# A change to a kernel

A Trainium2 kernel in raw Bass. Each change is traced through the code before it is run; then its result is given, and at the end why.

## The inputs

From the reference program:

~~~python
kernel_name = 'mk_cond_resid_d4_seqx_r2_b9a6c9'
~~~

The reference program's inputs, by name, type and shape:

~~~text
x: float32 [128, 128, 2048]
cond_128: float32 [128, 128]
fside_S_0: float32 [128]
L0_cond_weight: float32 [128, 32, 9]
L0_cond_c_weight: float32 [128, 128]
L1_cond_W0: float32 [128, 128]
L1_cond_b0: float32 [128]
L1_cond_W1: float32 [128, 128]
L1_cond_b1: float32 [128]
L1_cond_W2: float32 [128, 8]
L1_cond_b2: float32 [8]
L1_cond_weight: float32 [8, 128, 128, 1]
L1_cond_bias_k: float32 [8, 128]
L2_cond_W0: float32 [128, 128]
L2_cond_b0: float32 [128]
L2_cond_W1: float32 [128, 128]
L2_cond_b1: float32 [128]
L2_cond_W2: float32 [128, 8]
L2_cond_b2: float32 [8]
L2_cond_weight: float32 [8, 128, 128, 1]
L2_cond_bias_k: float32 [8, 128]
L3_cond_weight: float32 [128, 32, 9]
L3_cond_c_weight: float32 [128, 128]
~~~

## The kernel

This version passes the check below. Lines that stand in the diff are not repeated here, as marked.

~~~python
import concourse.bass as bass
from concourse import mybir
from contextlib import ExitStack
def cond_resid_kernel(nc: bass.Bass, a, out):
    f32, f32r = mybir.dt.float32, mybir.dt.float32r
    ALU, ACT, AX = mybir.AluOpType, mybir.ActivationFunctionType, mybir.AxisListType
    B, C, L = a["x"].shape
    GROUP = a["W0"].shape[0]
    TAPS = a["W0"].shape[1] // C
# ... lines 10 to 53 stand in the diff
        m_pair = sb("m_pair", [C, 2, C], f32r)
        m_saved = nc.dram_tensor("m_saved", [ODD, C, 2, C], f32).ap()
# ... lines 56 to 72 stand in the diff
        total = [sb(f"total{l}", [B, 1]) for l in range(2)]
# ... lines 74 to 94 stand in the diff
        small_loaded = sem("small_operands_loaded")
# ... lines 96 to 108 stand in the diff
        h2_ready = sem("hidden2_in_sbuf")
        score_done = sem("scores_in_psum")
        top_ready = sem("score_maximum_negated")
        exp_ready = sem("exponentials_ready")
        share_ready = sem("one_over_their_sum")
        att_ready = sem("attention_ready")
        diag_ready = sem("attention_on_diagonal")
        att_t_done = sem("attention_transposed_in_psum")
        att_t_ready = sem("attention_transposed_in_sbuf")
        mix_done = sem("mix_half_in_psum")
        mix_copied = sem("mix_half_in_sbuf")
        bias_l_done = sem("layer_bias_in_psum")
# ... lines 121 to 144 stand in the diff
        m_done = sem("middle_matrix_in_psum")
        m_ready = sem("middle_matrix_in_sbuf")
# ... lines 147 to 166 stand in the diff
        def halves(tile, half):
            return tile[:, half * PH // 2:(half + 1) * PH // 2, :]
        block = ctx.enter_context(nc.Block())
# ... lines 170 to 182 stand in the diff
            def spread_m(b, slot):
                sp.wait_ge(m_stored, DMA * (b + 1))
                for q in range(PH):
# ... lines 186 to 303 stand in the diff
                act.dma_start(expert[l][:, :, :], a[f"e{l}"].rearrange("k r c -> r k c")
                              ).then_inc(experts_loaded, DMA)
            act.wait_ge(small_loaded, DMA)
            for l in range(2):
# ... lines 308 to 314 stand in the diff
                                     ).then_inc(h2_ready, 1)
            for l in range(2):
                act.wait_ge(top_ready, l + 1)
                nc.scalar.activation(att[l][:, :], early[2 + l][0:B, 0:K], ACT.Exp, bias=top[l][:, :],
                                     accum_out=total[l][:, :]).then_inc(exp_ready, 1)
            for l in range(2):
                for n in range(2):
                    act.wait_ge(mix_done, 2 * l + n + 1)
                    nc.scalar.copy(mix[l][:, :, :].rearrange("p b k -> p (b k)")[:, n * N:(n + 1) * N],
                                   early[2 + n]).then_inc(mix_copied, 1)
            act.wait_ge(bias_l_done, 2)
# ... lines 326 to 385 stand in the diff
                        if k == 0:
                            wait(dve, m_done, b)
                        else:
                            dve.wait_ge(mix_ready[l], K * b + k)
                        nc.vector.scalar_tensor_tensor(mixed[l][:, :], expert[l][:, k, :],
                                                       mix[l][:, b, k:k + 1],
                                                       ident[:, :] if k == 0 else mixed[l][:, :],
# ... lines 393 to 453 stand in the diff
                for h in range(2):
                    ks = slice(h * K // 2, (h + 1) * K // 2)
                    nc.vector.tensor_tensor(vec_part[:, :, ks], mix[l][:, :, ks],
# ... lines 457 to 463 stand in the diff
                nc.vector.tensor_tensor(to[:, :], to[:, :], bias_l[:, l, :], ALU.add
                                        ).then_inc(vec_summed, 1)
# ... lines 466 to 549 stand in the diff
                for g in range(G):
                    for part, x in ((0, x1_hi), (0, x1_lo), (1, x1_hi)):
                        for q in range(PH):
                            mm = nc.tensor.matmul(tile[:, q, :], m_rows[rows_of(q), slot, g, part, :],
# ... lines 554 to 567 stand in the diff
                nc.tensor.matmul(early[l][:, 0:B], w0[l][:, :], cond_t[:, :], start=True, stop=True
                                 ).then_inc(h1_done, 1)
            for l in range(2):
                nc.tensor.matmul(early[2 + l][:, 0:B], cw[l][:, :], cond_t[:, :], start=True, stop=True
                                 ).then_inc(ctx_done, 1)
            for l in range(2):
                pe.wait_ge(h1_ready, l + 1)
                nc.tensor.matmul(early[l][:, 0:B], w1[l][:, :], h1[l][:, :], start=True, stop=True
                                 ).then_inc(h2_done, 1)
            pe.wait_ge(ident_ready, 1)
            pe.wait_ge(rows_loaded, 2 * DMA)
            pe.wait_ge(ctx_ready, 2)
            for l in range(2):
                pe.wait_ge(h2_ready, l + 1)
# ... lines 582 to 593 stand in the diff
                                    ).then_inc(att_t_done, 1)
            pe.wait_ge(exp_ready, 2)
            for l in range(2):
                pe.wait_ge(diag_ready, l + 1)
# ... lines 598 to 606 stand in the diff
                                 start=True, stop=True).then_inc(bias_l_done, 1)
            def expert_vectors(l):
                w, vector = ((expert_t, bias1), (expert[1], carried))[l]
                for k in range(K):
                    mm = nc.tensor.matmul(vec_ps[:, k // (K // 2), k % (K // 2) * B:][:, 0:B],
                                          w[:, k, :], vector[:, :], start=True, stop=True)
                mm.then_inc(vec_done, 1)
            pe.wait_ge(bias4_all, 1)
            pe.wait_ge(bias_l_ready, 1)
            pe.wait_ge(expert_t_loaded, DMA)
            expert_vectors(0)
            pe.wait_ge(mix_copied, 4)
            middle_matrix(0, banks[1])
            middle(0, 0, banks[0])
# ... lines 621 to 646 stand in the diff
    from concourse.bass_utils import run_bass_kernel_spmd
    def grouped(w):
        out_c, in_c, k = w.shape
        return w.reshape(out_c // in_c, in_c, in_c, k).transpose(2, 3, 0, 1).reshape(in_c, -1)
    v = {n: np.asarray(x) for n, x in inputs.items()}
    laid = {
        "x": v["x"],
        "W0": grouped(v["L0_cond_weight"]), "W1": grouped(v["L3_cond_weight"]),
        "e0": v["L1_cond_weight"][..., 0], "e1": v["L2_cond_weight"][..., 0].transpose(0, 2, 1),
        "e0_t": v["L1_cond_weight"][..., 0].transpose(0, 2, 1),
    }
    middle = [f"L{l + 1}_cond_" for l in range(2)]
    laid["small"] = np.concatenate(
        [v["cond_128"].T, v["fside_S_0"][:, None], *(v[n + "W0"] for n in middle),
         *(v[n + "W1"] for n in middle), v["L0_cond_c_weight"].T, v["L3_cond_c_weight"].T,
         *(v[n + "W2"] for n in middle), *(v[n + "b0"][:, None] for n in middle),
         *(v[n + "b1"][:, None] for n in middle)], axis=1)
    laid["b2"] = np.stack([v[n + "b2"] for n in middle])[None]
    laid["bias_k"] = np.stack([v[n + "bias_k"] for n in middle], axis=1)
    nc = bacc.Bacc("TRN2", target_bir_lowering=False, num_devices=1)
    arrays, args = {}, {}
    for name, x in laid.items():
        x = np.ascontiguousarray(x)
        arrays[f"in_{name}"] = x
        args[name] = nc.dram_tensor(f"in_{name}", x.shape, mybir.dt.from_np(x.dtype),
                                    kind="ExternalInput").ap()
    out = nc.dram_tensor("out", v["x"].shape, mybir.dt.from_np(v["x"].dtype),
                         kind="ExternalOutput").ap()
    cond_resid_kernel(nc, args, out)
    return run_bass_kernel_spmd(nc, [arrays], core_ids=[0]).results[0]["out"]
~~~

## The check

Each version is built for the chip and then run in the instruction-level simulator with its race detector on. The run must end, and the outputs must be finite and agree with the reference within bounds. A version can fail by a data race, a semaphore race, a deadlock, NaN or inf, wrong values, a read of memory that it has not written, or a refusal by the build. The simulator fills memory that was never written with NaN and refuses most reads of bytes that still belong to an earlier tile.

## Change 1, to the kernel above

~~~diff
--- before.py
+++ after.py
@@ -10,44 +10,26 @@
     G = C // GROUP
     PH = C // GROUP
     N = L // PH
-    BLK = (PH + TAPS - 1) // PH
-    HALO = BLK // 2
-    STRIPS = PH * BLK
+    EDGE = TAPS // 2
     K = a["e0"].shape[0]
     DMA = 16
     ODD = 2
-    out_rows = out.rearrange("b (g c) l -> b c g l", g=G)
-    def of_group(g):
-        return slice(g, G * (GROUP - 1) + g + 1, G)
     def rows_of(n):
         return slice(GROUP * n, GROUP * (n + 1))
-    def by_channel(columns):
-        return columns.rearrange("p (g c) -> p c g", g=G)
     ctx = ExitStack()
     with ctx:
         def sb(name, shape, dt=f32):
             return ctx.enter_context(nc.sbuf_tensor(name, shape, dt))
         def sem(name):
             return ctx.enter_context(nc.semaphore(name))
-        x_in = sb("x_in", [C, ODD, L])
-        x_hi = sb("x_hi", [C, PH // 2, N + 2 * HALO, 2], f32r)
-        x_lo = sb("x_lo", [C, PH // 2, N + 2 * HALO, 2], f32r)
+        x_in = sb("x_in", [C, ODD, L + 2 * EDGE])
         x1_hi = sb("x1_hi", [C, G, N], f32r)
         x1_lo = sb("x1_lo", [C, G, N], f32r)
-        x3_ch = sb("x3_ch", [C, PH, N])
-        x3_ph = sb("x3_ph", [C, G, N])
-        x3_hi = sb("x3_hi", [C, G, N + 2 * HALO], f32r)
-        x3_lo = sb("x3_lo", [C, G, N + 2 * HALO], f32r)
-        x4_ph = sb("x4_ph", [C, G, N])
-        x4_ch = sb("x4_ch", [C, PH, N])
-        x_out = sb("x_out", [C, ODD, L])
-        taps0 = sb("taps0", [C, TAPS, GROUP])
-        w0_hi = sb("w0_hi", [C, STRIPS, PH, GROUP], f32r)
-        w0_lo = sb("w0_lo", [C, STRIPS, PH, GROUP], f32r)
-        band = x_out[:, 1, 0:STRIPS * C].rearrange("r (j g o) -> r j g o", j=STRIPS, g=G)
-        w1_hi = sb("w1_hi", [C, BLK, G, C], f32r)
-        w1_lo = sb("w1_lo", [C, BLK, G, C], f32r)
+        x3 = sb("x3", [C, L + 2 * EDGE])
+        x4 = sb("x4", [C, ODD, G, N])
+        taps = [sb(f"taps{l}", [C, TAPS, G, GROUP]) for l in range(2)]
         expert = [sb(f"expert{l}", [C, K, C]) for l in range(2)]
+        expert_t = sb("expert_t", [C, K, C])
         mix = [sb(f"mix{l}", [C, B, K]) for l in range(2)]
         mixed = [sb(f"mixed{l}", [C, C]) for l in range(2)]
         m_t = sb("m_t", [C, C])
@@ -56,17 +38,18 @@
         m_rows = sb("m_rows", [C, ODD, G, 2, C], f32r)
         bias1 = sb("bias1", [C, B])
         bias_l = sb("bias_l", [C, 2, B])
-        bias4 = sb("bias4", [C, B])
         bias4_ch = sb("bias4_ch", [C, B])
+        bias4_g = sb("bias4_g", [C, G, B])
+        bias4 = sb("bias4", [C, G, B])
         bias3 = sb("bias3", [C, B])
-        bias3_ch = sb("bias3_ch", [C, B])
         carried = sb("carried", [C, B])
-        bias3_now = sb("bias3_now", [C, 1])
-        bias4_now = sb("bias4_now", [C, 1])
+        bias3_now = sb("bias3_now", [C, ODD])
+        bias4_now = sb("bias4_now", [C, ODD, G])
         ident = sb("ident", [C, C])
         ones = sb("ones", [C, C])
-        turn = sb("turn", [C, C])
         in_rank = sb("in_rank", [C, GROUP])
+        in_group = sb("in_group", [C, G])
+        spread = sb("spread", [C, PH, GROUP])
         b2 = sb("b2", [1, 2, K])
         bias_k = sb("bias_k", [K, 2, C])
         top = [sb(f"top{l}", [B, 1]) for l in range(2)]
@@ -74,21 +57,16 @@
         share = [sb(f"share{l}", [B, 1]) for l in range(2)]
         att = [sb(f"att{l}", [B, K]) for l in range(2)]
         att_t = sb("att_t", [K, 2, B])
-        att_diag = [t[0:B, :, :].rearrange("p g n -> p (g n)")[:, 0:B * K] for t in (x4_ph, x4_ch)]
-        expert_t = x3_ph[:, :, :].rearrange("p g n -> p (g n)")[:, 0:K * C].rearrange(
-            "p (k c) -> p k c", k=K)
-        vec_part = x3_ch[:, :, :].rearrange("p q n -> p (q n)")[:, 0:B * K].rearrange(
-            "p (b k) -> p b k", k=K)
-        spare = x3_ph[:, G // 2:, :].rearrange("p g n -> p (g n)")
-        small = spare[:, 0:a["small"].shape[1]]
+        att_diag = [sb(f"att_diag{l}", [B, B, K]) for l in range(2)]
+        vec_part = sb("vec_part", [C, B, K])
+        small = sb("small", list(a["small"].shape))
         columns = iter(range(small.shape[1]))
         def take(width):
             first = [next(columns) for _ in range(width)][0]
             return small[:, first:first + width]
         cond_t, side = take(B), take(1)
         w0, w1, cw, w2, b0, b1 = ([take(width) for l in range(2)] for width in (C, C, C, K, 1, 1))
-        spare = x3_ch[:, PH // 2:, :].rearrange("p q n -> p (q n)")
-        h1, h2 = ([spare[:, (2 * n + l) * B:(2 * n + l + 1) * B] for l in range(2)] for n in range(2))
+        h1, h2 = ([sb(f"h{n}_{l}", [C, B]) for l in range(2)] for n in (1, 2))
         banks = [ctx.enter_context(nc.psum_tensor(f"banks{n}", [C, PH, N], f32)) for n in range(2)]
         early = [banks[1][:, n, :] for n in range(PH)]
         vec_ps = banks[1][:, 0:2, 0:K // 2 * B]
@@ -96,13 +74,11 @@
         rows_loaded = sem("b2_and_bias_k_loaded")
         experts_loaded = sem("experts_loaded")
         expert_t_loaded = sem("transposed_experts_loaded")
-        taps0_loaded = sem("conv1_taps_loaded")
-        taps1_placed = sem("conv4_taps_placed")
-        zeroed = sem("ident_ones_halos_filled")
-        strips_zeroed = sem("conv1_weights_zeroed")
+        taps_loaded = [sem(f"taps{l}_loaded") for l in range(2)]
+        zeroed = sem("ident_ones_edges_filled")
         ident_ready = sem("identity_ready")
-        rank_ready = sem("row_in_group_mask_ready")
-        turn_ready = sem("channel_order_matrix_ready")
+        masks_ready = sem("rank_group_and_spread_masks_ready")
+        taps_ready = sem("taps_with_residual")
         h1_done = sem("hidden1_in_psum")
         h1_ready = sem("hidden1_in_sbuf")
         h2_done = sem("hidden2_in_psum")
@@ -121,24 +97,14 @@
         bias_l_ready = sem("layer_bias_in_sbuf")
         ctx_done = sem("context_in_psum")
         ctx_ready = sem("context_bias_in_sbuf")
-        bias4_done = sem("bias4_by_row_in_psum")
-        bias4_all = sem("bias4_by_row_in_sbuf")
+        bias4_g_ready = sem("bias4_by_group_ready")
+        bias4_done = sem("bias4_by_segment_row_in_psum")
+        bias4_all = sem("bias4_by_segment_row_in_sbuf")
         vec_done = sem("expert_vectors_in_psum")
         vec_weighted = sem("expert_vectors_weighted")
         vec_summed = sem("expert_vectors_summed")
-        bias3_done = sem("x3_bias_by_row_in_psum")
-        bias3_all = sem("x3_bias_by_row_in_sbuf")
-        taps0_ready = sem("conv1_taps_with_residual")
-        w0_hi_ready = sem("conv1_weights_high")
-        w0_lo_ready = sem("conv1_weights_low")
-        band_zeroed = sem("band_zeroed")
-        band_ready = sem("band_with_residual")
-        w1_hi_ready = sem("conv4_weights_high")
-        w1_lo_ready = sem("conv4_weights_low")
         x_loaded = [sem(f"x_loaded{n}") for n in range(ODD)]
-        x_hi_ready = sem("x_high_ready")
-        x_lo_ready = sem("x_low_ready")
-        conv1_done = sem("conv1_group_done")
+        conv1_done = sem("conv1_done")
         x1_high = sem("x1_half_high_ready")
         x1_split = sem("x1_half_split")
         mix_ready = [sem(f"mixed_matrix{l}_term_added") for l in range(2)]
@@ -147,20 +113,15 @@
         m_high = sem("middle_matrix_high_ready")
         m_split = sem("middle_matrix_split")
         m_stored = sem("middle_matrix_in_dram")
-        m_spread = sem("middle_matrix_spread_to_phase_rows")
+        m_spread = sem("middle_matrix_spread_to_segment_rows")
         bias3_ready = sem("x3_bias_ready")
-        mid_done = sem("middle_phase_done")
+        mid_done = sem("middle_done")
         x3_ready = sem("x3_half_evacuated")
-        x3_moved = [sem(f"x3_group{g}_moved_to_phase_rows") for g in range(G)]
-        x3_high = sem("x3_group_high_ready")
-        x3_split = sem("x3_group_split")
-        bias4_ready = sem("bias4_ready")
-        conv4_done = sem("conv4_group_done")
+        bias4_ready = sem("x4_bias_ready")
+        conv4_done = sem("conv4_done")
         x4_ready = sem("x4_half_evacuated")
-        x4_moved = sem("x4_moved_to_channel_rows")
-        x_joined = sem("x_out_half_joined")
         x_stored = [sem(f"x_stored{n}") for n in range(ODD)]
-        ALL_ZEROED = 2 + 4 * 2
+        ALL_ZEROED = 2 + 2 * ODD + 2
         def wait(eng, s, value):
             if not (isinstance(value, int) and value <= 0):
                 eng.wait_ge(s, value)
@@ -170,13 +131,8 @@
         @block.sync
         def _(sp):
             def load(b, slot):
-                wait(sp, x_lo_ready, b - 1)
-                sp.dma_start(x_in[:, slot, :], a["x"][b, :, :]).then_inc(x_loaded[slot], DMA)
-            def move_x3(b):
-                sp.wait_ge(x3_ready, 2 * b + 2)
-                for g in range(G):
-                    sp.dma_start(x3_ph[:, g, :], x3_ch[of_group(g), :, :]
-                                 ).then_inc(x3_moved[g], DMA)
+                wait(sp, conv1_done, b - 1)
+                sp.dma_start(x_in[:, slot, EDGE:L + EDGE], a["x"][b, :, :]).then_inc(x_loaded[slot], DMA)
             def save_m(b, slot):
                 sp.wait_ge(m_split, b + 1)
                 sp.dma_start(m_saved[slot, :, :, :], m_pair[:, :, :].bitcast(f32)).then_inc(m_stored, DMA)
@@ -186,118 +142,82 @@
                     sp.dma_start(m_rows[rows_of(q), slot, :, :, :].bitcast(f32),
                                  m_saved[slot, :, :, :].rearrange("(g c) t o -> c g t o", g=G)
                                  ).then_inc(m_spread, DMA)
-            def move_x4(b, half):
-                sp.wait_ge(x4_ready, 2 * b + half + 1)
-                for g in range(half * G // 2, (half + 1) * G // 2):
-                    sp.dma_start(x4_ch[of_group(g), :, :], x4_ph[:, g, :]
-                                 ).then_inc(x4_moved, DMA)
             def store(b, slot):
-                sp.wait_ge(x_joined, 2 * b + 2)
-                sp.dma_start(out_rows[b, :, :, :], x_out[:, slot, :]).then_inc(x_stored[slot], DMA)
-            def step(b, slot, first=False, load_next=True, last=False):
-                if not (first and slot == 0):
-                    move_x3(b - 1)
-                if load_next:
-                    load(b + 2, slot)
-                if not first:
+                sp.wait_ge(x4_ready, 2 * b + 2)
+                rows = out[b, :, :].rearrange("(g o) (p n) -> p o g n", g=G, p=PH)
+                for p in range(PH):
+                    sp.dma_start(rows[p], x4[rows_of(p), slot, :, :]).then_inc(x_stored[slot], DMA)
+            def step(b, slot, early=B, load_next=True, last=False):
+                if early >= 2:
                     store(b - 2, slot)
                 if not last:
                     save_m(b + 1, 1 - slot)
-                if not (first and slot == 0):
-                    move_x4(b - 1, 0)
+                if load_next:
+                    load(b + 2, slot)
                 if not last:
                     spread_m(b + 1, 1 - slot)
-                if not (first and slot == 0):
-                    move_x4(b - 1, 1)
             load(0, 0)
-            taps = a["W0"].rearrange("c (k g o) -> c k g o", k=TAPS, g=G)
-            for g in range(G):
-                sp.dma_start(taps0[rows_of(g), :, :], taps[:, :, g, :]).then_inc(taps0_loaded, DMA)
-            sp.dma_start(expert_t, a["e0_t"].rearrange("k r c -> r k c")).then_inc(expert_t_loaded, DMA)
-            load(1, 1)
-            sp.wait_ge(band_zeroed, 1)
-            taps = a["W1"].rearrange("c (k g o) -> c k g o", k=TAPS, g=G)
-            for p in range(PH):
-                rows, first = slice(p, PH * (GROUP - 1) + p + 1, PH), PH - 1 - p
-                sp.dma_start(band[rows, first:first + TAPS, :, :], taps).then_inc(taps1_placed, DMA)
+            for l in range(2):
+                for g in range(G):
+                    sp.dma_start(taps[l][rows_of(g), :, :, :],
+                                 a[f"W{l}"].rearrange("c (k g o) -> c k g o", k=TAPS, g=G)
+                                 ).then_inc(taps_loaded[l], DMA)
+                if l == 0:
+                    sp.dma_start(expert_t[:, :, :], a["e0_t"].rearrange("k r c -> r k c")
+                                 ).then_inc(expert_t_loaded, DMA)
+                    load(1, 1)
             save_m(0, 0)
             spread_m(0, 0)
             for b in range(ODD):
-                step(b, b, first=True)
+                step(b, b, early=b)
             with sp.Fori(1, B // ODD - 1) as i:
                 for odd in range(ODD):
                     step(ODD * i + odd, odd)
             for b in range(B - ODD, B):
                 step(b, b % ODD, load_next=False, last=(b == B - 1))
-            move_x3(B - 1)
-            store(B - 2, 0)
-            for half in range(2):
-                move_x4(B - 1, half)
-            store(B - 1, 1)
+            for b in range(B - ODD, B):
+                store(b, b % ODD)
             for slot in range(ODD):
-                sp.wait_ge(x_stored[slot], DMA * B // ODD)
+                sp.wait_ge(x_stored[slot], DMA * PH * B // ODD)
         @block.gpsimd
         def _(pool):
             pool.memset(ident[:, :], 0.0).then_inc(zeroed, 1)
             pool.memset(ones[:, :], 1.0).then_inc(zeroed, 1)
-            for h in (x_hi, x_lo):
-                for edge in (h[:, :, 0:HALO, :], h[:, :, N + HALO:N + 2 * HALO, :]):
-                    pool.memset(edge.bitcast(f32), 0.0).then_inc(zeroed, 1)
-            for h in (x3_hi, x3_lo):
-                for edge in (h[:, :, 0:HALO], h[:, :, N + HALO:N + 2 * HALO]):
-                    pool.memset(edge.bitcast(f32), 0.0).then_inc(zeroed, 1)
+            for row in (x_in[:, 0, :], x_in[:, 1, :], x3[:, :]):
+                for edge in (row[:, 0:EDGE], row[:, L + EDGE:L + 2 * EDGE]):
+                    pool.memset(edge, 0.0).then_inc(zeroed, 1)
             pool.wait_ge(zeroed, ALL_ZEROED)
             pool.affine_select(out=ident[:, :], in_=ident[:, :], compare_op=ALU.not_equal, fill=1.0,
                                base=0, pattern=[[-1, C]], channel_multiplier=1
                                ).then_inc(ident_ready, 1)
-            for w in (w0_hi, w0_lo):
-                pool.memset(w[:, :, :, :].bitcast(f32), 0.0).then_inc(strips_zeroed, 1)
-            pool.memset(band[:, :, :, :], 0.0).then_inc(band_zeroed, 1)
         @block.scalar
         def _(act):
-            def high_x(b, slot, turn):
-                act.wait_ge(x_loaded[slot], DMA * (turn + 1))
-                wait(act, conv1_done, G * b)
-                nc.scalar.copy(x_hi[:, :, HALO:N + HALO, :],
-                               x_in[:, slot, :].rearrange("c (n h i) -> c h n i", h=PH // 2, i=2)
-                               ).then_inc(x_hi_ready, 1)
-            def high_x1(b, tile, half):
-                if half == 0:
-                    wait(act, mid_done, PH * b)
-                act.wait_ge(conv1_done, G * b + (half + 1) * G // 2)
-                nc.scalar.copy(halves(x1_hi, half), halves(tile, half)).then_inc(x1_high, 1)
-            def join(b, slot, turn, half):
-                if half == 0:
-                    act.wait_ge(x4_moved, DMA * G * (b + 1))
-                    wait(act, x_stored[slot], DMA * turn)
-                    act.wait_ge(bias4_ready, b + 1)
-                nc.scalar.activation(halves(x_out[:, slot, :].rearrange("c (n p) -> c p n", p=PH), half),
-                                     halves(x4_ch, half), ACT.Identity, bias=bias4_now[:, :]
-                                     ).then_inc(x_joined, 1)
-            def evacuate_x4(b, tile, half):
-                if half == 0:
-                    wait(act, x4_moved, DMA * G * b)
-                act.wait_ge(conv4_done, G * b + (half + 1) * G // 2)
-                nc.scalar.copy(halves(x4_ph, half), halves(tile, half)).then_inc(x4_ready, 1)
-            def evacuate_x3(b, tile):
+            def high_x1(b, tile):
+                act.wait_ge(conv1_done, b + 1)
+                for half in range(2):
+                    nc.scalar.copy(halves(x1_hi, half), halves(tile, half)).then_inc(x1_high, 1)
+            def evacuate_x4(b, slot, turn, tile):
+                wait(act, x_stored[slot], DMA * PH * turn)
+                act.wait_ge(bias4_ready, b + 1)
+                act.wait_ge(conv4_done, b + 1)
+                for g in range(G // 2):
+                    done = nc.scalar.activation(x4[:, slot, g, :], tile[:, g, :], ACT.Identity,
+                                                bias=bias4_now[:, slot, g:g + 1])
+                done.then_inc(x4_ready, 1)
+            def evacuate_x3(b, slot, tile):
                 act.wait_ge(bias3_ready, b + 1)
-                act.wait_ge(mid_done, PH * (b + 1))
+                act.wait_ge(mid_done, b + 1)
                 for half in range(2):
-                    nc.scalar.activation(halves(x3_ch, half), halves(tile, half), ACT.Identity,
-                                         bias=bias3_now[:, :]).then_inc(x3_ready, 1)
-            def step(b, slot, turn, first=False, last=False):
-                if not first:
-                    for half in range(2):
-                        join(b - 2, slot, turn - 1, half)
-                for half in range(2):
-                    high_x1(b, banks[slot], half)
-                if not last:
-                    high_x(b + 1, 1 - slot, turn + slot)
-                if not (first and slot == 0):
-                    for half in range(2):
-                        evacuate_x4(b - 1, banks[1 - slot], half)
-                evacuate_x3(b, banks[slot])
-            act.dma_start(small, a["small"]).then_inc(small_loaded, DMA)
+                    columns = x3[:, EDGE:L + EDGE].rearrange("c (p n) -> c p n", p=PH)
+                    nc.scalar.activation(halves(columns, half), halves(tile, half), ACT.Identity,
+                                         bias=bias3_now[:, slot:slot + 1]).then_inc(x3_ready, 1)
+            def step(b, slot, turn, early=B):
+                if early >= 1:
+                    evacuate_x3(b - 1, 1 - slot, banks[1 - slot])
+                high_x1(b, banks[slot])
+                if early >= 1:
+                    evacuate_x4(b - 1, 1 - slot, turn - 1 + slot, banks[1 - slot])
+            act.dma_start(small[:, :], a["small"]).then_inc(small_loaded, DMA)
             act.dma_start(b2[:, :, :], a["b2"]).then_inc(rows_loaded, DMA)
             act.dma_start(bias_k[:, :, :], a["bias_k"]).then_inc(rows_loaded, DMA)
             for l in range(2):
@@ -308,7 +228,6 @@
                 act.wait_ge(h1_done, l + 1)
                 nc.scalar.activation(h1[l][:, :], early[l][:, 0:B], ACT.Gelu, bias=b0[l][:, :]
                                      ).then_inc(h1_ready, 1)
-            high_x(0, 0, 0)
             for l in range(2):
                 act.wait_ge(h2_done, l + 1)
                 nc.scalar.activation(h2[l][:, :], early[l][:, 0:B], ACT.Gelu, bias=b1[l][:, :]
@@ -326,60 +245,71 @@
             nc.scalar.copy(bias_l[:, :, :].rearrange("p l b -> p (l b)"), early[1][:, 2 * B:4 * B]
                            ).then_inc(bias_l_ready, 1)
             act.wait_ge(bias4_done, 1)
-            nc.scalar.copy(bias4_ch[:, :], early[0][:, 0:B]).then_inc(bias4_all, 1)
+            nc.scalar.copy(bias4[:, :, :].rearrange("p g b -> p (g b)"), early[0]).then_inc(bias4_all, 1)
             for b in range(2 * ODD):
-                step(b, b % ODD, b // ODD, first=(b < ODD))
-            with act.Fori(2, B // ODD - 1) as i:
+                step(b, b % ODD, b // ODD, early=b)
+            with act.Fori(2, B // ODD) as i:
                 for odd in range(ODD):
                     step(ODD * i + odd, odd, i)
-            for b in range(B - ODD, B):
-                step(b, b % ODD, b // ODD, last=(b == B - 1))
-            for half in range(2):
-                join(B - 2, 0, B // ODD - 1, half)
-            for half in range(2):
-                evacuate_x4(B - 1, banks[0], half)
-            for half in range(2):
-                join(B - 1, 1, B // ODD - 1, half)
+            evacuate_x3(B - 1, 1, banks[1])
+            evacuate_x4(B - 1, 1, B // ODD - 1, banks[1])
         @block.vector
         def _(dve):
             dve.wait_ge(ident_ready, 1)
             nc.vector.tensor_reduce(in_rank[:, :], ident[:, :].rearrange("p (g c) -> p c g", g=G),
-                                    AX.X, ALU.add).then_inc(rank_ready, 1)
-            nc.vector.tensor_copy(turn[:, :].rearrange("p (c g) -> p c g", g=G), by_channel(ident[:, :])
-                                  ).then_inc(turn_ready, 1)
+                                    AX.X, ALU.add).then_inc(masks_ready, 1)
+            nc.vector.tensor_reduce(in_group[:, :], ident[:, :].rearrange("p (g c) -> p g c", g=G),
+                                    AX.X, ALU.add).then_inc(masks_ready, 1)
+            dve.wait_ge(masks_ready, 2)
+            nc.vector.tensor_copy(spread[:, :, :], in_rank[:, :].unsqueeze(1).broadcast_to([C, PH, GROUP])
+                                  ).then_inc(masks_ready, 1)
+            def add_residual(l):
+                dve.wait_ge(taps_loaded[l], DMA * G)
+                centre = taps[l][:, EDGE, :, :]
+                nc.vector.tensor_tensor(centre, centre,
+                                        in_rank[:, :].unsqueeze(1).broadcast_to([C, G, GROUP]), ALU.add
+                                        ).then_inc(taps_ready, 1)
+            add_residual(0)
             dve.wait_ge(small_loaded, DMA)
-            for l, to in enumerate((bias1, bias4)):
+            for l, to in enumerate((bias1, bias4_ch)):
                 dve.wait_ge(ctx_done, l + 1)
                 nc.vector.tensor_scalar(to[:, :], early[2 + l][:, 0:B], side[:, :], None, ALU.add
                                         ).then_inc(ctx_ready, 1)
-            dve.wait_ge(taps0_loaded, DMA * G)
-            dve.wait_ge(rank_ready, 1)
-            nc.vector.tensor_tensor(taps0[:, TAPS // 2, :], taps0[:, TAPS // 2, :], in_rank[:, :], ALU.add
-                                    ).then_inc(taps0_ready, 1)
-            dve.wait_ge(taps0_ready, 1)
-            dve.wait_ge(strips_zeroed, 2)
-            for p in range(PH):
-                nc.vector.tensor_copy(w0_hi[:, p:p + TAPS, p, :], taps0[:, :, :]).then_inc(w0_hi_ready, 1)
+            dve.wait_ge(ctx_ready, 2)
+            nc.vector.tensor_tensor(bias4_g[:, :, :], bias4_ch[:, :].unsqueeze(1).broadcast_to([C, G, B]),
+                                    in_group[:, :].unsqueeze(2).broadcast_to([C, G, B]), ALU.mult
+                                    ).then_inc(bias4_g_ready, 1)
             for l in range(2):
                 dve.wait_ge(score_done, l + 1)
                 nc.vector.tensor_reduce(top[l][:, :], early[2 + l][0:B, 0:K], AX.X, ALU.max, negate=True
                                         ).then_inc(top_ready, 1)
-            for p in range(PH):
-                dve.wait_ge(w0_hi_ready, p + 1)
-                nc.vector.tensor_tensor(w0_lo[:, p:p + TAPS, p, :], taps0[:, :, :],
-                                        w0_hi[:, p:p + TAPS, p, :].bitcast(f32), ALU.subtract
-                                        ).then_inc(w0_lo_ready, 1)
-            def low_x(b, slot):
-                dve.wait_ge(x_hi_ready, b + 1)
-                nc.vector.tensor_tensor(x_lo[:, :, HALO:N + HALO, :],
-                                        x_in[:, slot, :].rearrange("c (n h i) -> c h n i", h=PH // 2, i=2),
-                                        x_hi[:, :, HALO:N + HALO, :].bitcast(f32), ALU.subtract
-                                        ).then_inc(x_lo_ready, 1)
-            def low_x1(b, tile, half):
-                dve.wait_ge(x1_high, 2 * b + half + 1)
-                nc.vector.tensor_tensor(halves(x1_lo, half), halves(tile, half),
-                                        halves(x1_hi, half).bitcast(f32), ALU.subtract
-                                        ).then_inc(x1_split, 1)
+            for l in range(2):
+                dve.wait_ge(exp_ready, l + 1)
+                nc.vector.reciprocal(share[l][:, :], total[l][:, :]).then_inc(share_ready, 1)
+                dve.wait_ge(share_ready, l + 1)
+                nc.vector.tensor_scalar(att[l][:, :], att[l][:, :], share[l][:, :], None, ALU.mult
+                                        ).then_inc(att_ready, 1)
+                dve.wait_ge(att_ready, l + 1)
+                nc.vector.tensor_tensor(att_diag[l][:, :, :],
+                                        att[l][:, :].unsqueeze(1).broadcast_to([B, B, K]),
+                                        ident[0:B, 0:B].unsqueeze(2).broadcast_to([B, B, K]), ALU.mult
+                                        ).then_inc(diag_ready, 1)
+            dve.wait_ge(att_t_done, 2)
+            nc.vector.tensor_copy(att_t[:, :, :].rearrange("k l b -> k (l b)"), early[1][0:K, 0:2 * B]
+                                  ).then_inc(att_t_ready, 1)
+            def low_x1(b, tile):
+                for half in range(2):
+                    dve.wait_ge(x1_high, 2 * b + half + 1)
+                    nc.vector.tensor_tensor(halves(x1_lo, half), halves(tile, half),
+                                            halves(x1_hi, half).bitcast(f32), ALU.subtract
+                                            ).then_inc(x1_split, 1)
+            def evacuate_x4(b, slot, turn, tile):
+                wait(dve, x_stored[slot], DMA * PH * turn)
+                dve.wait_ge(bias4_ready, b + 1)
+                dve.wait_ge(conv4_done, b + 1)
+                nc.vector.tensor_tensor(halves(x4[:, slot, :, :], 1), halves(tile, 1),
+                                        bias4_now[:, slot, G // 2:].unsqueeze(2).broadcast_to(
+                                            [C, G // 2, N]), ALU.add).then_inc(x4_ready, 1)
             def mix_experts(b):
                 for k in range(K):
                     for l in range(2):
@@ -393,61 +323,29 @@
                                                        ALU.mult, ALU.add).then_inc(mix_ready[l], 1)
             def split_m(b, tile):
                 dve.wait_ge(m_done, b + 1)
-                nc.vector.tensor_copy(m_t[:, :].rearrange("p (c g) -> p c g", g=G),
-                                      by_channel(tile[:, PH - 1, 0:C])).then_inc(m_ready, 1)
+                nc.vector.tensor_copy(m_t[:, :], tile[:, PH - 1, 0:C]).then_inc(m_ready, 1)
                 wait(dve, m_stored, DMA * b)
                 dve.wait_ge(m_ready, b + 1)
                 nc.vector.tensor_copy(m_pair[:, 0, :], m_t[:, :]).then_inc(m_high, 1)
                 dve.wait_ge(m_high, b + 1)
                 nc.vector.tensor_tensor(m_pair[:, 1, :], m_t[:, :], m_pair[:, 0, :].bitcast(f32),
                                         ALU.subtract).then_inc(m_split, 1)
-            def split_x3(b):
-                for g in range(G + 1):
-                    if g < G:
-                        dve.wait_ge(x3_moved[g], DMA * (b + 1))
-                        nc.vector.tensor_copy(x3_hi[:, g, HALO:N + HALO], x3_ph[:, g, :]
-                                              ).then_inc(x3_high, 1)
-                    if g >= 1:
-                        dve.wait_ge(x3_high, G * b + g)
-                        nc.vector.tensor_tensor(x3_lo[:, g - 1, HALO:N + HALO], x3_ph[:, g - 1, :],
-                                                x3_hi[:, g - 1, HALO:N + HALO].bitcast(f32),
-                                                ALU.subtract).then_inc(x3_split, 1)
-            def set_bias3(b):
-                wait(dve, x3_ready, 2 * b)
-                nc.vector.tensor_scalar(bias3_now[:, :], bias3_ch[:, bass.ds(b, 1)], 0.0, None, ALU.add
-                                        ).then_inc(bias3_ready, 1)
-            def set_bias4(b):
-                wait(dve, x_joined, 2 * b)
-                nc.vector.tensor_scalar(bias4_now[:, :], bias4_ch[:, bass.ds(b, 1)], 0.0, None, ALU.add
-                                        ).then_inc(bias4_ready, 1)
-            def step(b, slot, first=False, load_next=True, last=False):
-                if not (first and slot == 0):
-                    split_x3(b - 1)
-                set_bias3(b)
-                if not first:
-                    set_bias4(b - 2)
-                for half in range(2):
-                    low_x1(b, banks[slot], half)
+            def set_biases(b, slot):
+                wait(dve, x3_ready, 2 * (b - 1))
+                nc.vector.tensor_scalar(bias3_now[:, slot:slot + 1], bias3[:, bass.ds(b, 1)], 0.0, None,
+                                        ALU.add).then_inc(bias3_ready, 1)
+                wait(dve, x4_ready, 2 * (b - 1))
+                nc.vector.tensor_scalar(bias4_now[:, slot, :], bias4[:, :, b], 0.0, None,
+                                        ALU.add).then_inc(bias4_ready, 1)
+            def step(b, slot, turn, early=B, mix_next=True, last=False):
+                set_biases(b, slot)
                 if not last:
                     split_m(b + 1, banks[1 - slot])
-                    low_x(b + 1, 1 - slot)
-                if load_next:
+                if mix_next:
                     mix_experts(b + 2)
-            low_x(0, 0)
-            for l in range(2):
-                dve.wait_ge(exp_ready, l + 1)
-                nc.vector.reciprocal(share[l][:, :], total[l][:, :]).then_inc(share_ready, 1)
-                dve.wait_ge(share_ready, l + 1)
-                nc.vector.tensor_scalar(att[l][:, :], att[l][:, :], share[l][:, :], None, ALU.mult
-                                        ).then_inc(att_ready, 1)
-                dve.wait_ge(att_ready, l + 1)
-                nc.vector.tensor_tensor(att_diag[l].rearrange("p (b k) -> p b k", k=K),
-                                        att[l][:, :].unsqueeze(1).broadcast_to([B, B, K]),
-                                        ident[0:B, 0:B].unsqueeze(2).broadcast_to([B, B, K]), ALU.mult
-                                        ).then_inc(diag_ready, 1)
-            dve.wait_ge(att_t_done, 2)
-            nc.vector.tensor_copy(att_t[:, :, :].rearrange("k l b -> k (l b)"), early[1][0:K, 0:2 * B]
-                                  ).then_inc(att_t_ready, 1)
+                low_x1(b, banks[slot])
+                if early >= 1:
+                    evacuate_x4(b - 1, 1 - slot, turn - 1 + slot, banks[1 - slot])
             def carry_bias(l):
                 of, to = ((bias1, carried), (carried, bias3))[l]
                 dve.wait_ge(vec_done, l + 1)
@@ -457,7 +355,7 @@
                                             vec_ps[:, h, :].rearrange("p (k b) -> p b k", b=B),
                                             ALU.mult).then_inc(vec_weighted, 1)
                 dve.wait_ge(vec_weighted, 2 * l + 2)
-                nc.vector.tensor_reduce(to[:, :], vec_part, AX.X, ALU.add).then_inc(vec_summed, 1)
+                nc.vector.tensor_reduce(to[:, :], vec_part[:, :, :], AX.X, ALU.add).then_inc(vec_summed, 1)
                 dve.wait_ge(vec_summed, 3 * l + 1)
                 nc.vector.tensor_tensor(to[:, :], to[:, :], of[:, :], ALU.add).then_inc(vec_summed, 1)
                 dve.wait_ge(vec_summed, 3 * l + 2)
@@ -466,84 +364,41 @@
             dve.wait_ge(experts_loaded, 2 * DMA)
             dve.wait_ge(mix_copied, 4)
             mix_experts(0)
-            for half in range(2):
-                low_x1(0, banks[0], half)
+            low_x1(0, banks[0])
             split_m(0, banks[1])
             dve.wait_ge(bias_l_ready, 1)
             carry_bias(0)
             mix_experts(1)
             carry_bias(1)
-            dve.wait_ge(bias3_done, 1)
-            nc.vector.tensor_copy(bias3_ch[:, :], early[2][:, 0:B]).then_inc(bias3_all, 1)
-            dve.wait_ge(bias3_all, 1)
-            set_bias3(0)
+            dve.wait_ge(vec_summed, 6)
+            dve.wait_ge(bias4_all, 1)
+            set_biases(0, 0)
             split_m(1, banks[1])
-            low_x(1, 1)
             mix_experts(2)
-            dve.wait_ge(taps1_placed, DMA * PH)
-            for q in range(PH):
-                column = band[:, PH * HALO + PH - 1 - q, :, :]
-                same = ident[:, :].rearrange("r (o q) -> r q o", q=PH)[:, q, :]
-                nc.vector.tensor_tensor(column, column, same.unsqueeze(1).broadcast_to([C, G, GROUP]),
-                                        ALU.add).then_inc(band_ready, 1)
-            def columns_of(q):
-                return (band[:, PH - 1 - q:PH * (BLK - 1) + PH - q:PH, :, :],
-                        *(w[:, :, :, :].rearrange("r m g (o q) -> r q m g o", q=PH)[:, q]
-                          for w in (w1_hi, w1_lo)))
-            dve.wait_ge(band_ready, PH)
-            for q in range(PH):
-                whole, high, _ = columns_of(q)
-                nc.vector.tensor_copy(high, whole).then_inc(w1_hi_ready, 1)
-            for q in range(PH):
-                whole, high, low = columns_of(q)
-                dve.wait_ge(w1_hi_ready, q + 1)
-                nc.vector.tensor_tensor(low, whole, high.bitcast(f32), ALU.subtract
-                                        ).then_inc(w1_lo_ready, 1)
-            dve.wait_ge(bias4_all, 1)
+            add_residual(1)
             for b in range(1, 2 * ODD):
-                step(b, b % ODD, first=(b < ODD))
+                step(b, b % ODD, b // ODD, early=b)
             with dve.Fori(2, B // ODD - 1) as i:
                 for odd in range(ODD):
-                    step(ODD * i + odd, odd)
+                    step(ODD * i + odd, odd, i)
             for b in range(B - ODD, B):
-                step(b, b % ODD, load_next=False, last=(b == B - 1))
-            split_x3(B - 1)
-            set_bias4(B - 2)
-            set_bias4(B - 1)
+                step(b, b % ODD, b // ODD, mix_next=False, last=(b == B - 1))
+            evacuate_x4(B - 1, 1, B // ODD - 1, banks[1])
         @block.tensor
         def _(pe):
-            def conv1_strips(b, tile, strips):
-                for d in strips:
-                    shift, q = d // PH, d % PH
-                    for w, x in ((w0_hi, x_hi), (w0_hi, x_lo), (w0_lo, x_hi)):
+            def conv_taps(l, row, tile, which):
+                for t in which:
+                    for p in range(PH):
                         for g in range(G):
-                            mm = nc.tensor.matmul(
-                                tile[:, g, :], w[rows_of(g), d, :, :].rearrange("c q o -> c (q o)"),
-                                x[rows_of(g), q // 2, shift:shift + N, q % 2],
-                                start=(d == 0 and x is x_hi and w is w0_hi),
-                                stop=(d == STRIPS - 1 and w is w0_lo))
-                            if d == STRIPS - 1 and w is w0_lo:
-                                mm.then_inc(conv1_done, 1)
-            def conv1(b, tile):
-                pe.wait_ge(x_lo_ready, b + 1)
-                wait(pe, x4_ready, 2 * (b - 1))
-                conv1_strips(b, tile, range(STRIPS))
+                            mm = nc.tensor.matmul(tile[rows_of(p), g, :], taps[l][rows_of(g), t, g, :],
+                                                  row[rows_of(g), N * p + t:N * p + t + N],
+                                                  start=(t == 0), stop=(t == TAPS - 1))
+                return mm
             def middle_matrix(b, tile):
                 pe.wait_ge(mix_ready[0], K * (b + 1))
                 pe.wait_ge(mix_ready[1], K * (b + 1))
                 nc.tensor.matmul(tile[:, PH - 1, 0:C], mixed[0][:, :], mixed[1][:, :], start=True,
                                  stop=True).then_inc(m_done, 1)
-            def conv4(b, tile, m_aside):
-                for g in range(G):
-                    pe.wait_ge(x3_split, G * b + g + 1)
-                    if g == G - 1 and m_aside:
-                        pe.wait_ge(m_ready, b + 3)
-                    for m in range(BLK):
-                        for w, x in ((w1_hi, x3_hi), (w1_hi, x3_lo), (w1_lo, x3_hi)):
-                            mm = nc.tensor.matmul(tile[:, g, :], w[:, m, g, :], x[:, g, m:m + N],
-                                                  start=(m == 0 and x is x3_hi and w is w1_hi),
-                                                  stop=(m == BLK - 1 and w is w1_lo))
-                    mm.then_inc(conv4_done, 1)
             def middle(b, slot, tile):
                 pe.wait_ge(m_spread, DMA * G * (b + 1))
                 pe.wait_ge(x1_split, 2 * b + 2)
@@ -554,14 +409,25 @@
                                                   x[rows_of(q), g, :],
                                                   start=(g == 0 and part == 0 and x is x1_hi),
                                                   stop=(g == G - 1 and part == 1))
-                            if g == G - 1 and part == 1:
-                                mm.then_inc(mid_done, 1)
-            def step(b, slot, last=False):
-                conv1(b, banks[slot])
+                mm.then_inc(mid_done, 1)
+            FIRST = range(0, 4)
+            REST = range(4, TAPS)
+            def step(b, slot, turn, last=False):
+                loaded, evacuated = DMA * (turn + 1), 2 * (b - 1)
+                if not isinstance(b, int):
+                    loaded, evacuated = pe.to_reg(loaded), pe.to_reg(evacuated)
+                pe.wait_ge(taps_ready, 1)
+                pe.wait_ge(x_loaded[slot], loaded)
+                wait(pe, x4_ready, evacuated)
+                conv_taps(0, x_in[:, slot, :], banks[slot], FIRST)
+                pe.wait_ge(x3_ready, 2 * b)
                 if not last:
-                    pe.wait_ge(x3_ready, 2 * b)
                     middle_matrix(b + 1, banks[1 - slot])
-                conv4(b - 1, banks[1 - slot], not last)
+                conv_taps(0, x_in[:, slot, :], banks[slot], REST).then_inc(conv1_done, 1)
+                pe.wait_ge(taps_ready, 2)
+                if not last:
+                    pe.wait_ge(m_ready, b + 2)
+                conv_taps(1, x3, banks[1 - slot], range(TAPS)).then_inc(conv4_done, 1)
                 middle(b, slot, banks[slot])
             pe.wait_ge(small_loaded, DMA)
             for l in range(2):
@@ -582,12 +448,14 @@
                 nc.tensor.matmul(early[2 + l][0:B, 0:K], h2[l][:, :], w2[l][:, :], start=True, stop=False)
                 nc.tensor.matmul(early[2 + l][0:B, 0:K], ones[0:1, 0:B], b2[:, l, :], start=False,
                                  stop=True).then_inc(score_done, 1)
-            pe.wait_ge(turn_ready, 1)
-            nc.tensor.matmul(early[0][:, 0:B], turn[:, :], bias4[:, :], start=True, stop=True
+            pe.wait_ge(bias4_g_ready, 1)
+            pe.wait_ge(masks_ready, 3)
+            nc.tensor.matmul(early[0], spread[:, :, :].rearrange("c p o -> c (p o)"),
+                             bias4_g[:, :, :].rearrange("c g b -> c (g b)"), start=True, stop=True
                              ).then_inc(bias4_done, 1)
-            pe.wait_ge(w0_lo_ready, PH)
-            pe.wait_ge(x_lo_ready, 1)
-            conv1_strips(0, banks[0], range(0, STRIPS // 2))
+            pe.wait_ge(taps_ready, 1)
+            pe.wait_ge(x_loaded[0], DMA)
+            conv_taps(0, x_in[:, 0, :], banks[0], FIRST)
             pe.wait_ge(att_ready, 2)
             for l in range(2):
                 nc.tensor.transpose(early[1][0:K, l * B:(l + 1) * B], att[l][:, :], ident[0:B, 0:B]
@@ -598,9 +466,10 @@
                 for n in range(2):
                     if l == 1:
                         pe.wait_ge(mix_copied, n + 1)
-                    nc.tensor.matmul(early[2 + n], ones[0:B, :], att_diag[l][:, n * N:(n + 1) * N],
+                    nc.tensor.matmul(early[2 + n], ones[0:B, :],
+                                     att_diag[l][:, :, :].rearrange("p b k -> p (b k)")[:, n * N:(n + 1) * N],
                                      start=True, stop=True).then_inc(mix_done, 1)
-            conv1_strips(0, banks[0], range(STRIPS // 2, STRIPS))
+            conv_taps(0, x_in[:, 0, :], banks[0], REST).then_inc(conv1_done, 1)
             pe.wait_ge(att_t_ready, 1)
             for l in range(2):
                 nc.tensor.matmul(early[1][:, (2 + l) * B:(3 + l) * B], bias_k[:, l, :], att_t[:, l, :],
@@ -621,26 +490,20 @@
             pe.wait_ge(vec_summed, 3)
             pe.wait_ge(experts_loaded, 2 * DMA)
             expert_vectors(1)
-            pe.wait_ge(vec_summed, 6)
-            nc.tensor.matmul(early[2][:, 0:B], turn[:, :], bias3[:, :], start=True, stop=True
-                             ).then_inc(bias3_done, 1)
             pe.wait_ge(m_ready, 1)
             middle_matrix(1, banks[1])
-            pe.wait_ge(x_lo_ready, 2)
-            pe.wait_ge(bias3_all, 1)
+            pe.wait_ge(vec_summed, 6)
             pe.wait_ge(m_ready, 2)
-            conv1_strips(1, banks[1], range(STRIPS))
-            pe.wait_ge(x3_ready, 2)
-            middle_matrix(2, banks[0])
-            pe.wait_ge(w1_lo_ready, PH)
-            conv4(0, banks[0], True)
-            middle(1, 1, banks[1])
+            for b in range(1, ODD):
+                step(b, b % ODD, b // ODD)
             with pe.Fori(1, B // ODD - 1) as i:
                 for odd in range(ODD):
-                    step(ODD * i + odd, odd)
+                    step(ODD * i + odd, odd, i)
             for b in range(B - ODD, B):
-                step(b, b % ODD, last=(b == B - 1))
-            conv4(B - 1, banks[0], False)
+                step(b, b % ODD, b // ODD, last=(b == B - 1))
+            pe.wait_ge(taps_ready, 2)
+            pe.wait_ge(x3_ready, 2 * B)
+            conv_taps(1, x3, banks[1], range(TAPS)).then_inc(conv4_done, 1)
 def kernel(**inputs):
     import numpy as np
     import concourse.bacc as bacc
~~~

### Trace

1. The hunks in order.
- Shapes and buffers: x_in and x3 gain `EDGE` columns. Phase-row buffers and weight splits go. `x4`, `taps`, `expert_t`, `small`, `h1`/`h2`, `att_diag`, `vec_part` become own tensors.
- Masks `in_group`, `spread` come in; `turn` goes. `bias3_now`/`bias4_now` get two slots.
- Semaphores: `taps_ready`, `masks_ready`, `bias4_g_ready` are new. `conv1_done`, `mid_done`, `conv4_done` now count once per element.
- SP: x3/x4 moves go; store is `PH` DMAs; step order is store, save_m, load, spread_m.
- Pool: zeroes edges.
- ACT: copies x1, evacuates x3 and the first half of x4.
- DVE: masks, residual, biases, second half of x4.
- PE: `conv_taps` in fp32 replaces strips and bands; new waits and a new tail.

2. Shapes. The copy of `bias4` from all of `early[0]` needs G·B = N, and mix needs B·K = 2N. If C=128, GROUP=32, G=PH=4, K=8, B=128, N=512, each `[:, n, :]` is one 2 KiB bank and `banks` fill all eight. Large buffers (x_in 16 KiB, x1 16, x3 8, x4 16, taps 9, m_rows 8, experts 12, mix 8, att_diag 8) stay far below the limit.

3. Does `conv_taps` clash in PSUM? Output is `tile[rows_of(p), g, :]`, weights `taps[l][rows_of(g), ...]`: row tile g always goes to bank g, and column tile p to quadrant p. The Trainium skill on PSUM forbids different row tiles in one bank and quadrant at once; here none share. `start=(t == 0)` clears per bank and quadrant, so each (p, g) group is separate. `middle` uses row tile q into bank q. Closed.

4. Values. Residual: `in_rank` puts 1 at output o = own rank, on the centre tap. Rows after conv1 are (p, o), bank g. `m_rows` takes `(g c) t o -> c g t o`, and middle yields natural channels in bank q for segment q, which is how x3's `(p n)` view is laid. The store view `(g o) (p n) -> p o g n` inverts conv4's layout. `bias4` sums `spread` times `bias4_g` over c, leaving the one channel g·GROUP+o. Consistent.

5. First reads. `ALL_ZEROED` = 2 + 2·2 + 2 = 8; increments are ident, ones and 3 rows × 2 edges = 8. PE waits `ident_ready`, which follows, before the first conv. `add_residual(0)` reads `in_rank` after `masks_ready` 2. `spread` is covered by `masks_ready` 3 on PE, `bias4` by `bias4_all` before `set_biases(0, 0)`, and `bias3` by `vec_summed` 6.

6. Is x_in overwritten early? `load(b+2)` waits `conv1_done` b+1, so conv1(b) is over. PE waits `x_loaded[slot]` at 16·(turn+1). For b=2, turn 1: 32. Closed.

7. Is x3, now single, overwritten early? ACT writes x3(b) after `mid_done` b+1. On PE, conv4(b-1) is issued before middle(b), and the skill's tensor engine page says matmuls complete in program order. Closed. x1_hi: `high_x1(b)` follows `evacuate_x3(b-1)`, which waits `mid_done` b. x1_lo follows through `x1_high`.

8. m_rows: `spread_m(b+1)` rewrites what middle(b-1) read. `load(b+2)` before it waits `conv1_done` b+1, later than that middle. At b=B-2 no load runs, but `save_m(B-1)` waits `m_split` B, whose matrix product is in PE step B-2, after middle(B-3). Closed.

9. Bank reuse in PE step b. conv1(b) waits `x4_ready` 2(b-1); `middle_matrix(b+1)` waits `x3_ready` 2b; conv4(b-1) waits `m_ready` b+2; middle(b) waits `x1_split` 2b+2. ACT and DVE halves of x4 and x1 are on different banks at any time. At b=1 banks[1] is freed by `mix_copied` 4, `bias4_all`, `vec_summed` 6 and `m_ready` 2.

10. Deadlock? At a middle b, DVE waits `m_done` b+2, PE needs `x3_ready` 2b, ACT needs `bias3_ready` b and `mid_done` b, both from trip b-1. The next `x4_ready` needs `x_stored` of element b-3, stored in SP step b-1. No cycle. Slot counts: `turn - 1 + slot` is the turn of b-1 for either slot.

11. `x4_ready` now has two incrementers: ACT `done.then_inc(x4_ready, 1)` and DVE `ALU.add).then_inc(x4_ready, 1)`. Can a wait for 2(b+1) be met by ACT running ahead? In the steady loop, ACT's increment for element b+1 needs `conv4_done` b+2, issued in PE step b+2 after `wait(pe, x4_ready, evacuated)` with 2(b+1). So every one of the earlier increments is already in. Closed for those trips; the PE wait is the gate.

12. The tail has no such gate. It is `pe.wait_ge(taps_ready, 2)`, `pe.wait_ge(x3_ready, 2 * B)`, then conv4(B-1). The last `x4_ready` wait on PE was 2(B-2), at step B-1. SP's `store(B-2, 0)` waits 2(B-1).
With B=128: ACT increments for elements 0..127 can total 128 and DVE's for 0..125 total 126, sum 254 = 2·127. That meets store(126)'s wait without DVE's half of x4(126).

13. Does anything else hold ACT back? ACT's evacuation of 127 waits `x_stored[1]` (store 125), `bias4_ready` 128 (set at the start of DVE step 127) and `conv4_done` 128. conv4(127) needs `x3_ready` 256, hence middle(127), hence `x1_split` 256, from `low_x1(127)`. That precedes DVE's `evacuate_x4(126)` in the queue, so it does not wait for it. DVE's evacuation of 126 has no consumer in this chain. The wait for 254 can therefore be met by different increments, and store(126) can read `x4[:, 0, 2:4, :]` unordered with DVE's write. In usual timing DVE finishes long before, so values would be right.

14. Remaining: `bias4[:, :, b]` indexes by loop value as `mix[l][:, b, k:k+1]` does. `pe.to_reg` yields registers for two waits; the Trainium skill does not say more, and no printed line shows a conflict. conv operands are plain fp32 into fp32 PSUM.

15. Weighing. Layout, buffers and progress hold. The one open place is the last pair of elements, where a two-engine count loses the PE gate. It does not corrupt values on likely timing, but a detector that looks at ordering can report it as a semaphore race before the end; if the detector accepts the actual order, the version passes. Forecast: the ambiguous wait is reported.

Verdict before the run: it fails with a semaphore race (chance of passing: 42 in 100).

### Result

The version failed with a semaphore race.

~~~text
SemaphoreRace: Activation (I-350) increments semaphore 152:x4_half_evacuated from 255 to 256 and is not ordered after SP (I-205)'s wait for it >= 254, which can be met by DVE (I-985) (incremented it to 253) and also by this update: on hardware the wait may pass after either.
~~~

## Trying a fix

Steps 12 and 13 found this fault. SP (I-205)'s wait for 254 is the one in `store(B - 2, 0)`. Activation (I-350) taking semaphore 152 from 255 to 256 is likely its half of element 127, released by the tail's conv4, which no `x4_ready` wait precedes.

~~~diff
--- before.py
+++ after.py
@@ -504,4 +504,5 @@
             pe.wait_ge(taps_ready, 2)
             pe.wait_ge(x3_ready, 2 * B)
+            pe.wait_ge(x4_ready, 2 * (B - 1))
             conv_taps(1, x3, banks[1], range(TAPS)).then_inc(conv4_done, 1)
 def kernel(**inputs):
~~~

Both increments for element 127 need `conv4_done` 128, which now follows a PE wait for all 254 earlier ones, so they are ordered after the increments that SP counts. No deadlock appears: both halves of x4(126) need conv4(126) from PE step 127, `low_x1(127)` and store(124), none of which needs the tail. The last store counts the full 256. What remains is a fault hidden behind the first one. Chance of passing: 90 in 100.

The patched version passed the check.

The pass confirms that the wait orders element 127's increments; the patched version was not run on a chip. It cures the fault and gives up the overlap of the last conv4 with the evacuation of element 126. "which no `x4_ready` wait precedes" is false: PE step 127 waits for 252. "both halves of x4(126) need" `low_x1(127)` is false: DVE's alone queues behind it.

## Why change 1 failed

For a wait for at least a count, an increment that it did not count is safe when it is ordered after the wait or after the increments that the wait counted. The message applies this rule. Before the change ACT alone incremented `x4_ready`, in its own order, so each count named fixed halves.

A chip could be harmed: by the code, a late DVE would let the store send element 124's old bytes from slot 0. It needs unusual timing; not run.

The trace in hindsight. The forecast was right. Steps 11 to 13 decided it, and they hold: the gate inside `step`, the tail without it, and nothing else that holds ACT back. Step 2 rested on assumed shapes ("If C=128"), and step 13's slice `2:4` on G=4; the message's final 256 = 2B confirms only B=128. Step 13's remark that DVE usually finishes early was a guess. Step 15's doubt whether the detector judges by ordering is settled: it does.

To carry over. When a semaphore gains a second incrementing engine, check at each wait on it that every increment it does not count is ordered after that wait or after the increments it counts, and check the code after the loop separately, since a gate inside the step may be missing there.
